# A change to a kernel

A Trainium2 kernel in raw Bass. Each change is traced through the code before it is run; then its result is given, and at the end why.

## The inputs

The reference program's inputs, by name, type and shape:

~~~text
x: float32 [3125, 256]
src: int32 [50000]
dst: int32 [50000]
edge_type_8: int32 [50000]
edge_weight: float32 [50000]
L0_gnn_weight: float32 [256, 256]
L0_gnn_bias: float32 [256]
L1_gnn_weight: float32 [8, 256, 256]
L1_gnn_bias: float32 [256]
~~~

## The kernel

This version passes the check below. Parts that the changes do not touch are left out, as marked.

~~~python
import concourse.bass as bass
from concourse import mybir
from contextlib import ExitStack
def gnn_kernel(nc, x, src, dst, etype, ew, w0, b0, w1, b1, out):
    f32, i32 = mybir.dt.float32, mybir.dt.int32
    bf16, f16, f32r = mybir.dt.bfloat16, mybir.dt.float16, mybir.dt.float32r
    ALU = mybir.AluOpType
    ACT = mybir.ActivationFunctionType
    ds = bass.ds
    P = 128
    N, D = x.shape
    E = src.shape[0]
    R = w1.shape[0]
    KC = D // P
    NB = -(-N // P)
    NFULL = N // P
    NREST = N - NFULL * P
    NP = NB * P
    EP = 125
    EC = E // EP
    CH = 2
    CCS = (200, 200, 110, 135, 155)
    NS = len(CCS)
    CC = max(CCS)
    G = 5
    OFF = [sum(CCS[0 if s < CH else CH:s]) for s in range(NS)]
    TGS = [-(-EP * c // P) for c in CCS]
    TS = [tg + NB - 1 for tg in TGS]
    T, TG = max(TS), max(TGS)
    MS = [sum(TS[:s]) for s in range(NS + 1)]
    GS = [sum(TGS[:s]) for s in range(NS + 1)]
    FR = 4
    SR = FR * G
    LAG = 4
    AH = 5
    OR = 10
    RF = 4
    RING = 4
    RR = 32
    ENDING = 20
    EARLY, SOON = 30, 45
    assert EP * EC == E and sum(CCS[:CH]) == EC == sum(CCS[CH:])
    assert all(c % G == 0 and EP * c % P and tg % RF == 0 and t % LAG == 0 and P < t <= 2 * P and RR < tg < 256
               for c, tg, t in zip(CCS, TGS, TS))
    BEHIND = (0, 8, 3, 3, 3)
    def at_step(m, c):
        if m == 1:
            return c * EARLY // SOON if c < SOON else EARLY + (c - SOON) * (TS[m] - ENDING - EARLY) // (CCS[m + 1] - SOON)
        return c * (TS[m] - ENDING) // CCS[m + 1]
    def columns_at(m, t):
        return [c for c in range(CCS[m + 1]) if at_step(m, c) == t]
    def every(m):
        return 4 if TS[m] > 190 else 2
    def chain(m):
        return every(m) * NB
    def place_step(m, j):
        first, last = chain(m) + 24, TS[m] - ENDING - 7
        return first + j * (last - first) // (PAIRS - 1)
    TU = 5
    SG = 8
    HR = 2
    TAIL = 28
    G1 = R // 2
    CP = 130
    CQ = CCS[0] - CP
    FIRST = [4 + 4 * b for b in range(NB)]
    FAST = 32
    def middle_on_vector(c):
        return c // G % 2 == 1
    assert CP % G == 0 and FIRST[-1] + 25 <= CP and NB == TU * TU and FAST % RF == 0 and FAST + NB <= P
    def last_apart(s):
        return s == NS - 1
    def begins(s, k):
        return EP * CCS[s] * k // (NB - 1 if last_apart(s) else NB)
    def ends(s, k):
        return TS[s] if k == NB - 1 else begins(s, k + 1) // P + k + 1
    ENDED = [ends(NS - 1, k) for k in range(NB)]
    READY = [ends(CH - 1, k) for k in range(NB)]
    NEED = [[t - min(k for k in range(NB) if t < ends(s, k)) for t in range(TS[s])] for s in range(NS)]
    assert all(0 <= b - a <= 1 for n in NEED for a, b in zip(n, n[1:])) and all(n[-1] == tg - 1 for n, tg in zip(NEED, TGS))
    RANK_UNIT = 32768
    Q = 32
    PARTS = ((0, RANK_UNIT), (Q, P), (2 * Q, 1))
    KP = 3 * Q
    OTHER = 2.0 ** 20
    PAIRS = (NB + 1) // 2
    XP = ((0, 6), (6, 12), (12, 18), (18, NFULL))
    HELD = 20
    NSF = (5, 5, 2, 2, 2)
    EPS = 1e-5
    KEY_LOW = 16
    table0 = nc.dram_tensor("table0", [NP, D], f32, kind="Internal").ap()
    table1 = nc.dram_tensor("table1", [R * NP, D], f32, kind="Internal").ap()
    tables = (table0, table1)
    scattered = nc.dram_tensor("scattered", [P * T, 2], f32, kind="Internal").ap()
    back_rows = scattered.rearrange("(p t) k -> p (t k)", p=P)
    def col0(s):
        return CP + sum(CCS[1:s]) if s else 0
    ctx = ExitStack()
    with ctx:
        def sb(name, shape, dt=f32):
            return ctx.enter_context(nc.sbuf_tensor(name, shape, dt))
        at = {}
        def sb_under(name, shape, dt=f32):
            at[name] = -(-nc.sbuf_base // 32) * 32
            return sb(name, shape, dt)
        def sb_over(under, name, shape, dt, off=0):
            return nc.alloc_sbuf_tensor_at(name, shape, dt, offset=at[under] + off)
        def sem(name):
            return ctx.enter_context(nc.semaphore(name))
# ... lines 111 to 143 left out
        lo16 = [sb(f"lo16_{k}", [EP, CC], f16) for k in range(2)]
        assert 2 * max(CCS[CH:]) <= EC and max(CCS[CH:]) <= CCS[0]
        hi32 = [sb_over(f"ew_part{2 * k}", f"hi32_{k}", [EP, CCS[0]], f32) for k in range(2)]
        lo32 = [sb_over(f"ew_part{1 + k}", f"lo32_{k}", [EP, EC - CCS[0]], f32, off=k * CCS[0] * 4) for k in range(2)]
# ... lines 148 to 192 left out
        before = sb_over("rows", "before", [P, P], f32, off=HELD * D * 4)
# ... lines 194 to 207 left out
        rows1 = sb_over("w1_hi", "rows1", [P, RR, D], f32)
        assert RR * D * 4 == 2 * KC * R * D * 4 and at["w1_sb"] == at["w1_hi"] + KC * R * D * 4
        done = rows0[:, 0:NB, :]
        oh_m = sb("oh_m", [P, OR, P])
# ... lines 212 to 221 left out
        bank = [ctx.enter_context(nc.psum_tensor(f"bank{i}", [P, 512], f32)) for i in range(8)]
        SB = (0, 1, 6)
        RANK = bank[7]
        def bank_h0(k):
            return bank[(5, 3)[k % 2]][:, 0:D].rearrange("p (k n) -> p k n", k=KC)
        def bank_t0(k):
            return bank[(4, 2)[k % 2]][:, 0:D]
        def ring_of(s):
            return (oh_p0, oh_f0) if s < CH else (oh_p, oh_f)
        def sorted_field(s, k):
            return bank[SB[k // 2]][:, k % 2 * TS[s]:(k % 2 + 1) * TS[s]]
        transposed = bank[1][:, 0:D].rearrange("p (k n) -> p k n", k=KC)
        def steps_of(s, h):
            return min(P, TS[s] - h * P)
        def index_steps(s, h):
            return bank[SB[0]][0:steps_of(s, h), h * P:(h + 1) * P]
        def index_tiles(s):
            return bank[SB[0]][:, 2 * P:2 * P + TGS[s]]
        def ring_rows(s):
            return rows1 if s >= CH else rows0
        def table_bank(q):
            return bank[5 + q % 2]
        def totals(s):
            return RANK[0:KP, 0:CCS[s]]
        def place_bank(s, j):
            return (bank[2] if s == 0 and j % 2 else RANK)[0:EP, :]
        def column(k):
            return RANK[0:KP, 320 + k:321 + k]
        def message_bank(m, t):
            pair = t // 2 + (MS[m] - MS[CH] if m >= CH else 0) // 2
            return bank[2 + pair % (3 if m == 1 else 4)][:, t % 2 * D:(t % 2 + 1) * D]
        def message_ring(m, t):
            if m in (1, CH) and t < RING:
                return RING
            return 6 if m == 1 else 2 * RING
# ... lines 257 to 329 left out
            def edges(a):
                return a.rearrange("(p c) -> p c", p=EP)
# ... lines 332 to 379 left out
        def _(pool):
# ... lines 381 to 403 left out
            def gathers(s, table):
# ... lines 405 to 408 left out
                for t in range(TGS[s]):
                    g = GS[s] + t
                    if s == 0 and t == FAST:
                        pool.wait_ge(s_index, 1)
                    if t % RF == 0:
                        before_t, m = t + RF - 1 - RR, s
                        if before_t < 0 and s not in (0, CH):
                            before_t, m = before_t + TGS[s - 1], s - 1
                        if before_t >= 0:
# ... lines 418 to 435 left out
            def mean(b):
                nc.scalar.activation(x1_sb[:, b, :], x_sb[:, b, :], ACT.Identity, scale=-1.0 / D,
                                     accum_out=st_mean[:, b:b + 1]).then_inc(s_stats[0], 1)
            def deviation(b):
                nc.scalar.activation(x1_sb[:, b, :], x_sb[:, b, :], ACT.Square, bias=st_mean[:, b:b + 1],
                                     accum_out=st_sq[:, b:b + 1]).then_inc(s_stats[0], 1)
# ... lines 442 to 493 left out
            def sort_group(s, c):
                scaled_fields(s, c // G, c // G % FR, c + (OFF[s] if s < CH else 0))
            def phase(m):
                for c in range(0, CCS[m + 1], G):
                    sort_group(m + 1, c)
# ... lines 499 to 545 left out
        def _(dve):
            steps = [0]
            def mark(ins):
                steps[0] += 1
                ins.then_inc(s_dve, 1)
            def settled():
                dve.wait_ge(s_dve, steps[0])
            def step(ins):
                mark(ins)
                settled()
            V = nc.vector
# ... lines 557 to 571 left out
            def chunk(a, s):
                return a[:, OFF[s]:OFF[s] + CCS[s]]
            def own(a, s):
                return a[:, 0:CCS[s]]
            def buckets(s):
                node = dst_i if s < CH else src_i
                step(V.tensor_scalar(own(tmp_i, s), chunk(node, s), 7, None, ALU.logical_shift_right))
                step(V.tensor_copy(own(bucket, s), own(tmp_i, s)))
            KEY_PIECES, POSITION_PIECES = 8, 7
# ... lines 581 to 607 left out
            def all_keys(s):
                for piece in range(KEY_PIECES):
                    keys(s, piece)
            def first_half(s):
                return pos_acc[:, 0:CCS[s]]
            def both_halves(s):
                return pos_acc[:, 0:2 * CCS[s]]
            def masks(s, b):
                V.tensor_scalar(mask[:, b * CCS[s]:(b + 1) * CCS[s]], own(bucket, s), iota_p[0:EP, b:b + 1], None,
                                ALU.is_equal).then_inc(s_mask, 1)
            def count_ahead(s, piece=None):
                if piece in (None, 0):
                    dve.wait_ge(s_total, s + 1)
                    step(V.tensor_copy(own(in_column, s), totals(s)))
                if piece in (None, 1):
                    step(V.tensor_tensor_scan(own(ahead, s), own(in_column, s), own(in_column, s), 0.0, ALU.add, ALU.max))
            def counts(s):
                return ahead[0:NB, CCS[s] - 1:CCS[s]]
# ... lines 626 to 639 left out
            def take_places(s, j):
                dve.wait_ge(s_places, j + (s * PAIRS + 1))
                dve.wait_ge(s_min, j + s * PAIRS)
                acc = first_half(s) if j == PAIRS - 1 else both_halves(s)
                V.tensor_tensor(acc, acc, place_bank(s, j)[:, 0:CCS[s] if j == PAIRS - 1 else 2 * CCS[s]],
                                ALU.min).then_inc(s_min, 1)
            def block_edges(s, piece=None):
                count_ahead(s, piece)
                if piece in (None, 2):
                    V.tensor_scalar(diag[:, :], ident_q[:, :], counts(s), None, ALU.mult).then_inc(s_diag, 1)
            def rank_chain(s, u):
                if 1 <= u <= 3:
                    block_edges(s, u - 1)
                if u == 5:
                    order_keys(s, 0)
                if u == 8:
                    order_keys(s, 1)
                if 12 <= u <= 17:
                    begin_blocks(s, u - 12)
                if u in (21, 22):
                    step_tiles(s, u - 21)
# ... lines 661 to 691 left out
                    V.scalar_tensor_tensor(col_end[0:NB, :], begin_end[:, 1:2], 1.0, col_rank[0:NB, :], ALU.add, ALU.add)
                    step(V.tensor_scalar(at_rank[:, :], iota_p[0:NB, 0:NB], col_rank[0:NB, 0:1], None, ALU.is_equal))
                    step(V.tensor_scalar(ended[:, 0:TS[s]], iota_t16[0:NB, 0:TS[s]], col_start[0:NB, 0:1], None, ALU.is_ge))
                    V.scalar_tensor_tensor(ended[:, 0:TS[s]], iota_t16[0:NB, 0:TS[s]], col_end[0:NB, 0:1], ended[:, 0:TS[s]],
                                           ALU.is_ge, ALU.subtract).then_inc(s_ended, 1)
            def step_tiles(s, piece=None):
                k, n_steps = s % 3, TS[s]
                if piece in (None, 0):
                    dve.wait_ge(s_tilerow, s + 1)
                    V.tensor_scalar(tile_off[k][:, 0:n_steps], RANK[0:1, 0:n_steps], -float(D), float((NB - 1) * D), ALU.mult, ALU.min)
                    V.tensor_tensor(step_tile[:, 0:n_steps], iota_t16[0:1, 0:n_steps], RANK[0:1, T:T + n_steps], ALU.add)
                    for h in range(2):
                        n = steps_of(s, h)
                        last = V.tensor_scalar(tile_col[0:n, h:h + 1], RANK[0:n, 2 * T + h:2 * T + h + 1], part[0:n, 0:1],
                                               float(h * P), ALU.add, ALU.add)
                    if s in (CH - 1, NS - 1):
                        row, off = (done_row, done_off) if s == NS - 1 else (ready_row, ready_off)
                        V.tensor_scalar(row[:, :], RANK[0:1, 448:448 + NB], float(P), None, ALU.mult)
                        V.tensor_scalar(off[:, :], RANK[0:1, 448:448 + NB], float(D), None, ALU.mult)
                    step(last)
                if piece in (None, 1):
                    step(V.tensor_scalar(slot_off[k][:, 0:n_steps], step_tile[:, 0:n_steps], float(GS[s]), None, ALU.add))
                    for h in range(2):
                        n = steps_of(s, h)
                        V.tensor_scalar(at_tile[s % 2][0:n, h, 0:TGS[s]], iota_t16[0:n, 0:TGS[s]], tile_col[0:n, h:h + 1], None,
                                        ALU.is_equal)
                    step(V.tensor_scalar(slot_off[k][:, 0:n_steps], slot_off[k][:, 0:n_steps], RR - 1, D.bit_length() - 1,
                                         ALU.bitwise_and, ALU.logical_shift_left))
                    V.sem_inc(s_tileoff, 1)
            def positions(s, piece):
                n = CCS[s]
                as_i = own(tmp_i, s)
                as_f, _, tile_f, rank_f = (own(a, s) for a in scratch)
                tile_i, rank_i = (own(scratch[k], s).bitcast(i32) for k in (0, 1))
                settled()
                if piece == 0:
                    dve.wait_ge(s_min, (s + 1) * PAIRS)
                    mark(V.tensor_tensor(as_f, pos_acc[:, 0:n], pos_acc[:, n:2 * n], ALU.min))
                elif piece == 1:
                    mark(V.tensor_scalar(as_i, as_f, OTHER, None, ALU.add))
                elif piece == 2:
                    V.tensor_scalar(tile_i, as_i, 7, 255, ALU.logical_shift_right, ALU.bitwise_and)
                    mark(V.tensor_scalar(rank_i, as_i, RANK_UNIT.bit_length() - 1, None, ALU.logical_shift_right))
                elif piece == 3:
                    V.tensor_copy(tile_f, tile_i)
                    mark(V.tensor_copy(rank_f, rank_i))
                elif piece == 4:
                    mark(V.tensor_scalar(as_i, as_i, P - 1, None, ALU.bitwise_and))
                elif piece == 5:
                    mark(V.tensor_tensor(own(pos_t[s % 2], s), tile_f, rank_f, ALU.add))
                else:
                    step(V.tensor_copy(own(pos_p[s % 2], s), as_i))
                    V.sem_inc(s_positions, 1)
            def all_positions(s):
                for piece in range(POSITION_PIECES):
                    positions(s, piece)
            group_of = [EP, P, G]
            def over_places(a, c):
                return a[:, c:c + G].rearrange("p (m g) -> p m g", m=1).broadcast_to(group_of)
            def sort_fields(s, c, group, r):
                places, into = ring_of(s)
                dve.wait_ge(s_sortfree, c + (G + col0(s)))
                V.tensor_tensor(places[:, r, :, :], iota_g16[0:EP, :, :], over_places(pos_p[s % 2], c),
                                ALU.is_equal).then_inc(s_ohp, 1)
                if s < CH:
                    dve.wait_ge(s_ohp, group + col0(s) // G + 1)
                    V.tensor_tensor(into[0][:, r, :, :], places[:, r, :, :], over_places(hi16[s % 2], c), ALU.mult)
                    V.tensor_tensor(into[1][:, r, :, :], places[:, r, :, :], over_places(lo16[s % 2], c), ALU.mult)
                if s == 0:
                    V.tensor_tensor(into[2][:, r, :, :], places[:, r, :, :], over_places(ew16[0], c), ALU.mult)
                    if middle_on_vector(c):
                        V.tensor_tensor(into[3][:, r, :, :], places[:, r, :, :], over_places(ew16[1], c), ALU.mult)
            def sort_tile(s, c):
                V.tensor_scalar(oh_t[:, c % SR, 0:TS[s]], iota_t16[0:EP, 0:TS[s]], pos_t[s % 2][:, c:c + 1], None,
                                ALU.is_equal).then_inc(s_sortready, 1)
            def steps_wide(a, s):
                return a[:, 0:TS[s]]
            def decode_index(s):
                q = s % 2
                dec_i, dec_j = (steps_wide(dec[k], s).bitcast(i32) for k in (0, 1))
                dec_f, dec_g = steps_wide(dec[2], s), steps_wide(dec[3], s)
                dve.wait_ge(s_sorted, s + 1)
                step(V.tensor_copy(dec_g, sorted_field(s, 0)))
                step(V.scalar_tensor_tensor(dec_f, dec_g, float(KEY_LOW * P), sorted_field(s, 1), ALU.mult, ALU.add))
                if s == 0:
                    dve.wait_ge(s_back, 16)
                    step(V.tensor_tensor(dec_f, dec_f, back[:, :, 0], ALU.add))
                step(V.tensor_copy(dec_i, dec_f))
                step(V.tensor_scalar(dec_j, dec_i, 7, None, ALU.logical_shift_right))
                V.tensor_scalar(steps_wide(idx[q], s).bitcast(f32), dec_j, -float(KEY_LOW), 0.0, ALU.add,
                                ALU.max).then_inc(s_idxstep, 1)
            def turn_index(s):
                dve.wait_ge(s_idxturned, s + 1)
                for h in range(2):
                    last = V.tensor_copy(idx_T[0:steps_of(s, h), h, :], index_steps(s, h))
                last.then_inc(s_idxT, 1)
            def fast_index():
                dve.wait_ge(s_fastturned, 1)
                V.tensor_copy(idx_T[:, 0, :], index_steps(0, 0)).then_inc(s_fastT, 1)
                dve.wait_ge(s_fasttile, 1)
                V.tensor_copy(idx[0][:, 0:FAST], index_tiles(0)[:, 0:FAST]).then_inc(s_fast, 1)
                dve.wait_ge(s_idxturned, 1)
                V.tensor_copy(idx_T[0:steps_of(0, 1), 1, :], index_steps(0, 1)).then_inc(s_idxT, 1)
            def tile_index(s):
                lo = 0 if s else FAST
                dve.wait_ge(s_idxtile, s + 1)
                V.tensor_copy(idx[s % 2][:, lo:TGS[s]], index_tiles(s)[:, lo:]).then_inc(s_index, 1)
            def decode_local(s):
                q = s % 2
                dec_i, dec_k = (steps_wide(dec[k], s).bitcast(i32) for k in (0, 3))
                dec_f, dec_g = steps_wide(dec[2], s), steps_wide(dec[3], s)
                at, weight = steps_wide(local[q], s), steps_wide(ew_s[q], s)
                step(V.tensor_scalar(dec_k, dec_i, P - 1, None, ALU.bitwise_and))
                step(V.tensor_copy(at, dec_k))
                step(V.tensor_scalar(dec_g, dec_f, 0.0, -2.0 * P, ALU.is_equal, ALU.mult))
                step(V.tensor_tensor(at, at, dec_g, ALU.add))
                if s < CH:
                    step(V.tensor_copy(dec_g, sorted_field(s, 2)))
                    step(V.tensor_tensor(dec_g, dec_g, sorted_field(s, 3), ALU.add))
                    step(V.tensor_tensor(weight, dec_g, sorted_field(s, 4), ALU.add))
                if s == 0:
                    step(V.tensor_tensor(weight, weight, back[:, :, 1], ALU.add))
                V.sem_inc(s_decoded, 1)
            def one_hot(s, t):
                slot = (MS[s] + t) % OR
                if s < CH:
                    V.tensor_scalar(oh_m[:, slot, :], iota_p[:, :], local[s % 2][:, t:t + 1],
                                    ew_s[s % 2][:, t:t + 1], ALU.is_equal, ALU.mult).then_inc(s_ohm, 1)
                else:
                    V.tensor_scalar(oh_m[:, slot, :], iota_p[:, :], local[s % 2][:, t:t + 1], None,
                                    ALU.is_equal).then_inc(s_ohm, 1)
            def offsets(s, t):
                _, got = nc.values_load_multi_w_load_instructions(
                    tile_off[s % 3][0:1, t:t + LAG], engines=[mybir.EngineType.DVE], min_val=0,
                    max_val=(NB - 1) * D, skip_runtime_bounds_check_because="step_tiles() clamps them")
                return got
            def accumulate(s, off, t):
                acc = (x1_sb if s < CH else agg1)[:, :, :].rearrange("p b d -> p (b d)")
                dve.wait_ge(s_acc, MS[s] + t + 1)
                V.tensor_tensor(acc[:, ds(off, D)], acc[:, ds(off, D)], message_bank(s, t), ALU.add).then_inc(s_acc, 1)
            def steps_of_phase(m, side=None, summed=None, after=None):
                for t in range(TS[m]):
                    back = (m, t - LAG) if t >= LAG else (m - 1, TS[m - 1] - LAG + t) if m not in (0, CH) else None
                    if back and t % LAG == 0:
                        got = offsets(*back)
                    if back and t % 2 == 0:
                        dve.wait_ge(s_msg, MS[back[0]] + back[1] + 2)
                    if m + 1 < NS:
                        for c in columns_at(m, t):
                            if c % G == 0:
                                sort_fields(m + 1, c, c // G, c // G % FR)
                            sort_tile(m + 1, c)
                    if side:
                        side(t)
                    if t + AH < TS[m]:
                        one_hot(m, t + AH)
                    elif m + 1 < NS:
                        one_hot(m + 1, t + AH - TS[m])
                    if back:
                        accumulate(back[0], got[t % LAG], back[1])
                        if summed and back[0] == m:
                            summed(back[1] + 1)
                    if after:
                        after(t)
            def last_sums(m, summed=None):
                got = offsets(m, TS[m] - LAG)
                for u in range(LAG):
                    t = TS[m] - LAG + u
                    if u % 2 == 0:
                        dve.wait_ge(s_msg, MS[m] + t + 2)
                    accumulate(m, got[u], t)
                    if summed:
                        summed(t + 1)
            def rank_side(m, t):
                s, gap = m + 2, every(m)
                if t % gap == 1 and t // gap < NB:
                    masks(s, t // gap)
                if chain(m) <= t < chain(m) + 23:
                    rank_chain(s, t - chain(m))
                if 0 <= t - chain(m) - 26 < KEY_PIECES:
                    keys(s, t - chain(m) - 26)
                for j in range(PAIRS):
                    if t == place_step(m, j) + (3 if gap == 4 else 2):
                        take_places(s, j)
                if 0 <= t - (TS[m] - ENDING - 3) < POSITION_PIECES:
                    positions(s, t - (TS[m] - ENDING - 3))
            def next_side(m, t):
                u = t - (TS[m] - ENDING)
                s = m + 1
                if u == BEHIND[s] + (3 if s < CH else 2):
                    decode_index(s)
                if u == (13 if s < CH else 9):
                    turn_index(s)
                if u == (14 if s < CH else 11):
                    decode_local(s)
                if u == (16 if s < CH else 13):
                    tile_index(s)
            def both_sides(m):
                def side(t):
                    if m + 2 < NS:
                        rank_side(m, t)
                    if m + 1 < NS:
                        next_side(m, t)
                return side
            def phase(m):
                if m + 2 < NS:
                    buckets(m + 2)
                steps_of_phase(m, side=both_sides(m))
            dve.wait_ge(s_dst, 16)
            buckets(0)
            for b in range(NB):
                masks(0, b)
            iota_q = iota_q16[0:NB, 0:3, :].rearrange("p a q -> p (a q)")
            step(V.tensor_scalar(ident_q[:, :], iota_q, part[0:NB, 0:1], None, ALU.is_equal))
            block_edges(0)
            order_keys(0)
            begin_blocks(0)
            dve.wait_ge(s_edges, 48)
            all_keys(0)
            for j in range(PAIRS):
                take_places(0, j)
            all_positions(0)
            scattered_cols = slice(CP, CCS[0])
            V.tensor_copy(pay[:, :, 1], ew_f[:, scattered_cols])
            V.scalar_tensor_tensor(pay[:, :, 0], hi16[0][:, scattered_cols], float(KEY_LOW * P),
                                   lo16[0][:, scattered_cols], ALU.mult, ALU.add)
            V.scalar_tensor_tensor(place[:, :], pos_p[0][:, scattered_cols], float(T), pos_t[0][:, scattered_cols],
                                   ALU.mult, ALU.add).then_inc(s_pay, 1)
            step(V.tensor_copy(ew16[0][:, :], ew_f[:, :]))
            V.tensor_copy(ew_part[0][:, :], ew16[0][:, :])
            step(V.tensor_tensor(ew_f[:, :], ew_f[:, :], ew16[0][:, :], ALU.subtract))
            step(V.tensor_copy(ew16[1][:, :], ew_f[:, :]))
            V.tensor_copy(ew_part[1][:, :], ew16[1][:, :])
            V.tensor_tensor(ew_part[2][:, :], ew_f[:, :], ew16[1][:, :], ALU.subtract).then_inc(s_ewpart, 1)
            dve.wait_ge(s_std[0], 1)
            step(V.reciprocal(rstd[:, :], st_std[:, :]))
            step(V.tensor_tensor(shift[:, :], st_mean[:, :], rstd[:, :], ALU.mult))
            V.sem_inc(s_norm[0], 1)
            def rank_part(c):
                if c == 1:
                    step_tiles(0)
                if c == 2:
                    buckets(1)
                if 3 <= c < 3 + NB:
                    masks(1, c - 3)
                if c == 32:
                    block_edges(1)
                if c == 42:
                    order_keys(1)
                if c == 52:
                    begin_blocks(1)
                if c == 62:
                    step_tiles(1)
                if c >= 74 and (c - 74) % 4 == 0 and (c - 74) // 4 < PAIRS:
                    take_places(1, (c - 74) // 4)
            dve.wait_ge(s_const, 3)
            for c in range(CP):
                if c % G == 0:
                    sort_fields(0, c, c // G, c // G % FR)
                sort_tile(0, c)
                rank_part(c)
            decode_index(0)
            fast_index()
            decode_local(0)
            tile_index(0)
            for u in range(AH):
                one_hot(0, u)
            all_keys(1)
            all_positions(1)
            dve.wait_ge(s_x1, 32)
            phase(0)
            x1_flat = x1_sb[:, :, :].rearrange("p b d -> p (b d)")
            def table_part(t):
                if t in (4, 8):
                    k = t // 4 - 1
                    dve.wait_ge(s_whi, k + 1)
                    V.tensor_tensor(w1_lo[:, k, :, :], w1_sb[:, k, :, :], w1_hi[:, k, :, :].bitcast(f32),
                                    ALU.subtract).then_inc(s_wlo, 1)
                for k in range(NB):
                    if t == READY[k] + LAG:
                        _, (off,) = nc.values_load_multi_w_load_instructions(
                            ready_off[0:1, k:k + 1], engines=[mybir.EngineType.DVE], min_val=0,
                            max_val=(NB - 1) * D,
                            skip_runtime_bounds_check_because="ready_off holds block numbers times D")
                        dve.wait_ge(s_acc, MS[1] + READY[k] + 1)
                        V.tensor_tensor(x1_flat[:, ds(off, D)], x1_flat[:, ds(off, D)], bias0[:, :],
                                        ALU.add).then_inc(s_biased, 1)
                        dve.wait_ge(s_biased, k + 1)
                        V.bn_stats(bn6[:, k, :], x1_flat[:, ds(off, D)]).then_inc(s_agg, 1)
                    if t == READY[k] + LAG + 1:
                        dve.wait_ge(s_agg, k + 1)
                        V.bn_aggr(mv[:, k, :], bn6[:, k, :]).then_inc(s_stats[1], 1)
                    if t == READY[k] + LAG + 6:
                        dve.wait_ge(s_std[1], k + 1)
                        V.reciprocal(rstd[:, k:k + 1], st_std[:, k:k + 1]).then_inc(s_recip, 1)
                    if t == READY[k] + LAG + 7:
                        dve.wait_ge(s_recip, k + 1)
                        V.scalar_tensor_tensor(shift[:, k:k + 1], mv[:, k, 0:1], -1.0, rstd[:, k:k + 1],
                                               ALU.mult, ALU.mult).then_inc(s_norm[1], 1)
                    if t == READY[k] + 19:
                        dve.wait_ge(s_hT[1], k + 1)
                        if k >= HR:
                            dve.wait_ge(s_mm[1], (k + 1 - HR) * G1)
                        V.tensor_tensor(hT_lo[:, k % HR, :, :], transposed, hT_hi[:, k % HR, :, :].bitcast(f32),
                                        ALU.subtract).then_inc(s_hlo, 1)
            dve.wait_ge(s_bias, 32)
            buckets(CH + 1)
            steps_of_phase(1, side=both_sides(1), after=table_part)
            last_sums(1)
            for t in range(TS[1], TS[1] + TAIL):
                table_part(t)
            for q in range(NB * G1 - SG, NB * G1):
                dve.wait_ge(s_stored1[q % SG], 16 * (q // SG + 1))
            V.tensor_copy(agg1[:, NB // 2:NB, :], bias1[:, :].rearrange("p (b d) -> p b d", b=1)
                          .broadcast_to([P, NB - NB // 2, D])).then_inc(s_agginit, 1)
            dve.wait_ge(s_agginit, 2)
            for m in range(CH, NS - 1):
                phase(m)
            agg_flat = agg1[:, :, :].rearrange("p b d -> p (b d)")
            def output(t):
                if t not in ENDED:
                    return
                k = ENDED.index(t)
                dve.wait_ge(s_acc, MS[NS - 1] + t + 1)
                if k < NB - 1:
                    _, (off,) = nc.values_load_multi_w_load_instructions(
                        done_off[0:1, k:k + 1], engines=[mybir.EngineType.DVE], min_val=0, max_val=(NB - 1) * D,
                        skip_runtime_bounds_check_because="done_off holds block numbers times D")
                    got, own = agg_flat[:, ds(off, D)], x1_flat[:, ds(off, D)]
                else:
                    got, own = agg1[:, k, :], x1_sb[:, k, :]
                V.scalar_tensor_tensor(done[:, k, :], got, 0.0, own, ALU.max, ALU.add).then_inc(s_final, 1)
            steps_of_phase(NS - 1, summed=output)
            last_sums(NS - 1, output)
        @block.tensor
        def _(pe):
            TE = nc.tensor
            pe.sem_inc(s_sortfree, SR)
            def count_block(s, b):
                if b == 0 and s:
                    pe.wait_ge(s_min, s * PAIRS)
                    pe.wait_ge(s_tileoff, s)
                pe.wait_ge(s_mask, s * NB + b + 1)
                last = TE.matmul(totals(s), tape[:, NB - 1 - b:NB - 1 - b + KP], mask[:, b * CCS[s]:(b + 1) * CCS[s]],
                                 start=(b == 0), stop=(b == NB - 1))
                if b == NB - 1:
                    last.then_inc(s_total, 1)
            def key_rows(s):
                pe.wait_ge(s_diag, s + 1)
                TE.matmul(RANK[0:NB, 208:208 + KP], ones[0:NB, 0:NB], diag[:, :], start=True,
                          stop=True).then_inc(s_keyrow, 1)
            def begin_blocks(s):
                pe.wait_ge(s_fewer, s + 1)
                kw = dict(start=True, stop=True)
                TE.matmul(column(0), lie_before[:, :], ones[0:NB, 0:1], **kw)
                TE.matmul(column(1), fewer[:, :], ones[0:NB, 0:1], **kw).then_inc(s_ordered, 1)
            def spread_places(s, j):
                bs = range(2 * j, min(2 * j + 2, NB))
                if j == 0:
                    pe.wait_ge(s_first, s + 1)
                    if s:
                        pe.wait_ge(s_tileoff, s + 1)
                    else:
                        pe.wait_ge(s_selw, 1)
                ahead_of = 2 if s == 0 else 1
                if j >= ahead_of:
                    pe.wait_ge(s_min, s * PAIRS + j + 1 - ahead_of)
                into, n_cols = place_bank(s, j), CCS[s]
                TE.matmul(into[:, 0:len(bs) * n_cols], rank_w[:, :], mask[:, bs[0] * n_cols:(bs[-1] + 1) * n_cols],
                          start=True, stop=False)
                for n, b in enumerate(bs):
                    last = TE.matmul(into[:, n * n_cols:(n + 1) * n_cols], sel_w[:, b, :], first16[:, 0:n_cols],
                                     start=False, stop=(n == len(bs) - 1))
                last.then_inc(s_places, 1)
            def step_tiles(s):
                pe.wait_ge(s_ended, s + 1)
                kw = dict(start=True, stop=True)
                TE.matmul(RANK[0:1, 0:TS[s]], part[0:NB, 0:1], ended[:, 0:TS[s]], **kw)
                TE.matmul(RANK[0:1, T:T + TS[s]], col_rank[0:NB, 0:1], ended[:, 0:TS[s]], **kw)
                for h in range(2):
                    n = steps_of(s, h)
                    TE.matmul(RANK[0:n, 2 * T + h:2 * T + h + 1], ended[:, h * P:h * P + n], col_rank[0:NB, 0:1], **kw)
                TE.matmul(RANK[0:1, 448:448 + NB], part[0:NB, 0:1], at_rank[:, :], **kw).then_inc(s_tilerow, 1)
            def turn_index(s):
                pe.wait_ge(s_idxstep, s + 1)
                steps = idx[s % 2][:, :].bitcast(f32)
                for h in range(2):
                    last = TE.transpose(index_steps(s, h), steps[:, h * P:h * P + steps_of(s, h)], ident[:, :])
                last.then_inc(s_idxturned, 1)
            def fast_index():
                pe.wait_ge(s_idxstep, 1)
                steps = idx[0][:, :].bitcast(f32)
                TE.transpose(index_steps(0, 0), steps[:, 0:P], ident[:, :]).then_inc(s_fastturned, 1)
                pe.wait_ge(s_fastT, 1)
                TE.matmul(index_tiles(0)[:, 0:FAST], idx_T[:, 0, :], at_tile[0][:, 0, 0:FAST], start=True,
                          stop=True).then_inc(s_fasttile, 1)
                pe.wait_ge(s_fast, 1)
                TE.transpose(index_steps(0, 1), steps[:, P:P + steps_of(0, 1)], ident[:, :]).then_inc(s_idxturned, 1)
            def tile_index(s):
                pe.wait_ge(s_idxT, s + 1)
                lo = 0 if s else FAST
                for h in range(2):
                    n = steps_of(s, h)
                    last = TE.matmul(index_tiles(s)[:, lo:], idx_T[0:n, h, :], at_tile[s % 2][0:n, h, lo:TGS[s]],
                                     start=(h == 0), stop=(h == 1))
                last.then_inc(s_idxtile, 1)
            def sort_edges(s, kind):
                for k in range(0, NSF[s], 2):
                    w = TS[s] * min(2, NSF[s] - k)
                    last = TE.matmul(bank[SB[k // 2]][:, 0:w], zeros16[0:EP, 0:P], zeros16[0:EP, 0:w],
                                     start=(kind == "open"), stop=(kind == "close"))
                if kind == "close":
                    last.then_inc(s_sorted, 1)
            def sort_column(s, c):
                pe.wait_ge(s_fieldready, c + (col0(s) + 1))
                pe.wait_ge(s_sortready, c + (col0(s) + 1))
                _, fields = ring_of(s)
                for k in range(NSF[s]):
                    last = TE.matmul(sorted_field(s, k), fields[k][:, c // G % FR, :, c % G], oh_t[:, c % SR, 0:TS[s]],
                                     start=False, stop=False)
                last.then_inc(s_sortfree, 1)
            rows_flat = [ring_rows(s)[:, :, :].rearrange("p r d -> p (r d)") for s in range(NS)]
            def slots(s, t):
                _, got = nc.values_load_multi_w_load_instructions(
                    slot_off[s % 3][0:1, t:t + LAG], engines=[mybir.EngineType.PE], min_val=0,
                    max_val=(RR - 1) * D, skip_runtime_bounds_check_because="step_tiles() masks them")
                return got
            def step_message(m, t, slot):
                pe.wait_ge(s_ohm, MS[m] + t + 1)
                if t == 0 or NEED[m][t] > NEED[m][t - 1]:
                    g = GS[m] + NEED[m][t]
                    pe.wait_ge(s_rows[g % RR], 16 * (g // RR + 1))
                if t % 2 == 0 and MS[m] + t >= message_ring(m, t):
                    pe.wait_ge(s_acc, MS[m] + t + 3 - message_ring(m, t))
                TE.matmul(message_bank(m, t), oh_m[:, (MS[m] + t) % OR, :], rows_flat[m][:, ds(slot, D)],
                          start=True, stop=True).then_inc(s_msg, 1)
            def phase(m, side=None):
                pe.wait_ge(s_decoded, m + 1)
                sort = m + 1 < NS
                if sort:
                    pe.wait_ge(s_index, m + 1)
                    sort_edges(m + 1, "open")
                for t in range(TS[m]):
                    if t % LAG == 0:
                        got = slots(m, t)
                    step_message(m, t, got[t % LAG])
                    if sort:
                        lag = BEHIND[m + 1]
                        for c in columns_at(m, t - lag):
                            sort_column(m + 1, c)
                        if t == TS[m] - ENDING + lag - 1:
                            sort_edges(m + 1, "close")
                        u = t - (TS[m] - ENDING)
                        if u == (11 if m + 1 < CH else 6):
                            turn_index(m + 1)
                        if u == (15 if m + 1 < CH else 10):
                            tile_index(m + 1)
                    if side:
                        side(t)
                    if m + 2 < NS:
                        ranks(m, t)
            def ranks(m, t):
                s, gap = m + 2, every(m)
                if t % gap == gap - 1 and t // gap < NB:
                    count_block(s, t // gap)
                if t == chain(m) + 4:
                    key_rows(s)
                if t == chain(m) + 9:
                    begin_blocks(s)
                if t == chain(m) + 18:
                    step_tiles(s)
                for j in range(PAIRS):
                    if t == place_step(m, j):
                        spread_places(s, j)
            pe.wait_ge(s_const, 1)
            for b in range(NB):
                count_block(0, b)
            key_rows(0)
            begin_blocks(0)
            for j in range(PAIRS):
                spread_places(0, j)
            pe.wait_ge(s_zero, 1)
            pe.wait_ge(s_w, 16)
            sort_edges(0, "open")
            pe.wait_ge(s_positions, 1)
            step_tiles(0)
            def table0_part(c):
                for b in range(NB):
                    if c == FIRST[b] + 4:
                        pe.wait_ge(s_h[0], b + 1)
                        if b > 1:
                            pe.wait_ge(s_hT[0], b - 1)
                        for j in range(KC):
                            last = TE.transpose(bank_h0(b)[:, j, :], h0[:, b % TU, j * P:(j + 1) * P], ident[:, :])
                        last.then_inc(s_tp[0], 1)
                    if c == FIRST[b] + 15:
                        pe.wait_ge(s_hT[0], b + 1)
                        if b > 1:
                            pe.wait_ge(s_staged, b - 1)
                        for j in range(KC):
                            last = TE.matmul(bank_t0(b), hT0[:, b % TU, j, :], w0_sb[:, j, :],
                                             start=(j == 0), stop=(j == KC - 1))
                        last.then_inc(s_mm[0], 1)
            for c in range(CP):
                sort_column(0, c)
                table0_part(c)
                if 4 <= c < 4 + NB:
                    count_block(1, c - 4)
                if c == 33:
                    key_rows(1)
                if c == 44:
                    begin_blocks(1)
                if c == 54:
                    step_tiles(1)
                if c >= 66 and (c - 66) % 4 == 0 and (c - 66) // 4 < PAIRS:
                    spread_places(1, (c - 66) // 4)
            sort_edges(0, "close")
            fast_index()
            tile_index(0)
            phase(0)
            def table_part(t):
                for k in range(NB):
                    if t == READY[k] + 13:
                        pe.wait_ge(s_h[1], k + 1)
                        if k:
                            pe.wait_ge(s_hlo, k)
                        for j in range(KC):
                            last = TE.transpose(transposed[:, j, :], h_ring[:, k % HR, j * P:(j + 1) * P], ident[:, :])
                        last.then_inc(s_tp[1], 1)
                    half = t - READY[k] - 18
                    if 0 <= half < G1 * KC:
                        g, j = divmod(half, KC)
                        q = k * G1 + g
                        if half == 0:
                            pe.wait_ge(s_hlo, k + 1)
                        if j == 0 and q >= 2:
                            pe.wait_ge(s_bankfree, q - 1)
                        for v, (h, w) in enumerate(((hT_hi, w1_hi), (hT_hi, w1_lo), (hT_lo, w1_hi))):
                            last = TE.matmul(table_bank(q)[:, :], h[:, k % HR, j, :],
                                             w[:, j, 2 * g:2 * g + 2, :].rearrange("p r d -> p (r d)"),
                                             start=(j + v == 0), stop=(j == KC - 1 and v == 2))
                        if j == KC - 1:
                            last.then_inc(s_mm[1], 1)
            pe.wait_ge(s_w, 16 * (1 + KC))
            phase(1, side=table_part)
            pe.wait_ge(s_wlo, KC)
            for t in range(TS[1], TS[1] + TAIL):
                table_part(t)
            for m in range(CH, NS):
                phase(m)
_INS = ['x', 'src', 'dst', 'edge_type_8', 'edge_weight', 'L0_gnn_weight', 'L0_gnn_bias', 'L1_gnn_weight', 'L1_gnn_bias']
_OUTS = [((3125, 256), 'float32')]
def kernel(**inputs):
    import numpy as _np
    import concourse.bacc as _bacc
    from concourse import mybir as _mybir
    from concourse.bass_utils import run_bass_kernel_spmd as _run
    nc = _bacc.Bacc("TRN2", target_bir_lowering=False, num_devices=1)
    arrays, args = {}, []
    for name in _INS:
        a = _np.ascontiguousarray(inputs[name])
        arrays[f"in_{name}_dram"] = a
        args.append(nc.dram_tensor(f"in_{name}_dram", a.shape, _mybir.dt.from_np(a.dtype), kind="ExternalInput").ap())
    for i, (shape, dtype) in enumerate(_OUTS):
        dt = _mybir.dt.from_np(_np.dtype(dtype))
        args.append(nc.dram_tensor(f"out_{i}_dram", shape, dt, kind="ExternalOutput").ap())
    gnn_kernel(nc, *args)
    r = _run(nc, [arrays], core_ids=[0])
    return r.results[0]["out_0_dram"]
~~~

## The check

Each version is built for the chip and then run in the instruction-level simulator with its race detector on. The run must end, and the outputs must be finite and agree with the reference within bounds. A version can fail by a data race, a semaphore race, a deadlock, NaN or inf, wrong values, a read of memory that it has not written, or a refusal by the build. The simulator fills memory that was never written with NaN and refuses most reads of bytes that still belong to an earlier tile.

## Change 1, to the kernel above

~~~diff
--- before.py
+++ after.py
@@ -864,8 +864,12 @@
                         summed(t + 1)
             def rank_side(m, t):
                 s, gap = m + 2, every(m)
-                if t % gap == 1 and t // gap < NB:
+                if m == 1 and t == LAG:
+                    buckets(s)
+                if t % gap == 1 and t // gap < NB and (m != 1 or t > gap):
                     masks(s, t // gap)
+                if m == 1 and t == gap:
+                    masks(s, 0)
                 if chain(m) <= t < chain(m) + 23:
                     rank_chain(s, t - chain(m))
                 if 0 <= t - chain(m) - 26 < KEY_PIECES:
@@ -882,10 +886,10 @@
                     decode_index(s)
                 if u == (13 if s < CH else 9):
                     turn_index(s)
-                if u == (14 if s < CH else 11):
+                if u == (14 if s < CH else 12):
+                    tile_index(s)
+                if u == (15 if s < CH else 14):
                     decode_local(s)
-                if u == (16 if s < CH else 13):
-                    tile_index(s)
             def both_sides(m):
                 def side(t):
                     if m + 2 < NS:
@@ -995,7 +999,6 @@
                         V.tensor_tensor(hT_lo[:, k % HR, :, :], transposed, hT_hi[:, k % HR, :, :].bitcast(f32),
                                         ALU.subtract).then_inc(s_hlo, 1)
             dve.wait_ge(s_bias, 32)
-            buckets(CH + 1)
             steps_of_phase(1, side=both_sides(1), after=table_part)
             last_sums(1)
             for t in range(TS[1], TS[1] + TAIL):
@@ -1144,7 +1147,7 @@
                         u = t - (TS[m] - ENDING)
                         if u == (11 if m + 1 < CH else 6):
                             turn_index(m + 1)
-                        if u == (15 if m + 1 < CH else 10):
+                        if u == (13 if m + 1 < CH else 9):
                             tile_index(m + 1)
                     if side:
                         side(t)
@@ -1152,7 +1155,9 @@
                         ranks(m, t)
             def ranks(m, t):
                 s, gap = m + 2, every(m)
-                if t % gap == gap - 1 and t // gap < NB:
+                if m == 1 and t == gap:
+                    count_block(s, 0)
+                if t % gap == gap - 1 and t // gap < NB and (m != 1 or t > gap):
                     count_block(s, t // gap)
                 if t == chain(m) + 4:
                     key_rows(s)
~~~

### Trace

1. The hunks in order.
 - `rank_side`, m == 1: `buckets(3)` moves in at t == LAG = 4, and `masks(3, 0)` moves from t = 1 to t = 4. Touches `tmp_i`, `bucket`, `mask`, `s_dve`, `s_mask`.
 - `next_side`: for s = 1, `tile_index` goes from u = 16 to 14 and `decode_local` from 14 to 15. For s >= 2, `tile_index` goes from 13 to 12 and `decode_local` from 11 to 14. Touches `idx`, `idx_T`, bank 0, banks 1 and 6 for s = 1, `dec`, `local`, `ew_s`, `s_index`, `s_decoded`.
 - `buckets(CH + 1)` before `steps_of_phase(1)` is removed.
 - PE `phase`: `tile_index` goes from u = 15 to 13 for s = 1, and from 10 to 9 for s >= 2.
 - PE `ranks`, m == 1: `count_block(3, 0)` goes from t = 3 to t = 4. Touches RANK (bank 7) and `s_mask`.

2. Constants. D = 256, NB = 25, and TGS = 196, 196, 108, 132, 152. Hence TS = 220, 220, 132, 156, 176, `every` is 4 for m = 0, 1 and 2 for m = 2, and ENDING = 20. CH + 1 = 3 equals m + 2 for m = 1, so the same section is bucketed.

3. Is every mask of section 3 made once and after its buckets? At t = 4 DVE issues `buckets(3)`, then tests `t % gap == 1` (4 % 4 = 0, false), then `masks(s, 0)`. At t = 1 the new clause `t > gap` blocks it. At t = 5, 5 // 4 = 1 gives `masks(3, 1)`; the last is t = 97, b = 24. PE: t = 3 is blocked, t = 4 counts block 0, t = 7 counts block 1, and t = 99 counts block 24. `start=(b == 0)` still opens the group and block 24 closes it. For m = 0 and m = 2 the clause `m != 1` is true, so their schedule is unchanged. `buckets` ends with `step(V.tensor_copy(own(bucket, s), ...))`, whose `settled()` wait covers the read by `masks(3, 0)`. The Trainium skill (VectorE: DVE Perf Modes) warns that a same-engine read-after-write needs a semaphore; that wait is one.

4. Does anything between the old and the new place of `buckets(3)` use `bucket` or `tmp_i`? DVE steps 0 to 3 of phase 1 do `sort_fields(2)`, `sort_tile(2)`, `one_hot` and `accumulate`. `sort_fields` reads `pos_p[0]`, and `sort_tile` reads `pos_t[0]`. The printed `tmp_i` user `positions(2)` ran at t = 197..203 of phase 0, ending in `step`. `masks(2, b)` had all been consumed long before. `rank_chain(3)` begins at t = 100, and `keys(3)` at 126. Closed in the printed code.

5. Can `masks(3, 0)` overwrite `mask` while PE reads it for section 2? The last readers are `spread_places(2, j)`, each ending in `last.then_inc(s_places, 1)`. `take_places(2, 12)` waits `s_places` >= 12 + 2*13 + 1 = 39 at t = 196 of phase 0, on DVE itself. That precedes the write in DVE order.

6. RANK reuse by `count_block(3, 0)`: it waits `s_min` >= 39 (three sections of 13) and `s_tileoff` >= 3, both of which are incremented in phase 0. The wait `s_mask` >= 3*25 + 1 = 76 is met exactly by `masks(3, 0)`. Increments stay in block order with one producer, so a count cannot be met by another block's mask.

7. Could the wait at PE t = 4 close a cycle? DVE before its side at t = 4 waits `s_msg` >= MS[1] + 0 + 2, that is PE messages 0 and 1. It also waits for `s_sortfree` in `sort_fields(2, c)`: with `c*30//45`, c = 5 falls at t = 3, and its threshold is 10 + col0(2), while SR = 20 was given at the start; the count is short of nothing from section 2. `table_part(4)`, which waits `s_whi`, comes after the side. PE at t = 4 needs `s_ohm` for step 4, issued at DVE step 219 of phase 0. `s_acc` at t = 4 needs MS[1] + 4 + 3 - 6 or -ring; `message_ring(1, 4)` is 6, giving MS[1] + 1, the sum of step 0. DVE makes that sum at t = 4, after the masks and before `table_part`, waiting only on messages 0 and 1. No cycle.

8. Registers: `offsets(1, 0)` is loaded at t = 4 before the side and used after it. `buckets` adds tensor instructions and waits only.

9. New handshake for s = 1 (m = 0). PE closes the sort at u = 7. DVE decodes at u = 11, and PE turns at u = 11 on `s_idxstep`. DVE copies at u = 13 on `s_idxturned`. PE tile matmul at u = 13 waits `s_idxT` >= 2, given by DVE at u = 13. DVE copies the tile at u = 14 on `s_idxtile`, from PE u = 13. What else holds PE by then? At u = 12, `s_acc` >= MS + t + 3 - 8, the sum of step u = 6, made by DVE at u = 10. DVE at u = 14 first waits for messages u = 10 and 11. All links point backward.

10. For s >= 2. DVE decodes at u = 3 + 2 = 5; PE turns at 6; DVE copies at 9; PE tile at 9; DVE tile at 12. PE at u = 8 in phase 1 has ring 6: it needs the sum of step u = 4, made by DVE at u = 8. DVE at u = 9 waits only for PE u = 6. Fine.

11. Phase 1 has a link pointing forward: PE `table_part` at READY[k] + 18 waits `s_hlo` >= k + 1, which DVE gives at READY[k] + 19. So could a DVE side wait at step t + 1 need PE beyond its own side at t? The moved DVE wait at u = 12 needs PE u = 9, and PE issues `tile_index` before `side(t)`. Three steps of slack. The moved masks wait on nothing from PE. Closed.

12. Is `decode_local` late for `one_hot(s, 0)`? The first next-section one-hot is issued when t + AH = TS[m], which is u = 15. In `steps_of_phase`, `side(t)` runs before the one-hot. For s = 1 `decode_local` is at u = 15 in that side, and its last write of `weight` goes through `step`. So `local[1]` and `ew_s[1]` are complete. For s >= 2 it is at u = 14. This is the tightest spot; the line order `if side: side(t)` closes it.

13. Does the earlier tile work destroy what `decode_local` still reads? It reads `dec[0]`, `dec[2]` and, for s = 1, `sorted_field(1, 2..4)`. SB puts fields 2, 3 in bank 1 and 4 in bank 6. The turn and tile results live in bank 0: columns 0..255, then 256..451 for TGS = 196. `tile_index` and `turn_index` write `idx` and `idx_T`, not `dec`. During phase 0 the messages use banks 2 to 5. Banks 1 and 6 are next written in phase 1, after `pe.wait_ge(s_decoded, m + 1)`. For s >= 2 only `dec` is read. `positions` pieces run at u = -3..3, before decoding at u = 5, so a shared scratch would not matter either.

14. Bank 0 conflicts. PE's tile matmul waits for `s_idxT`, after DVE has read both step halves. DVE's read waits for `s_idxtile`. PE's next write there is `sort_edges(m + 1, "open")`, behind `s_index`. The Trainium skill (PSUM) asks for such semaphore guards by bank, and each pair has one. Overwriting `idx[s % 2]` follows PE's transposes through the turned, copied, tiled chain.

15. Gathers can begin sooner since `s_index` comes earlier. Part of `gathers` is left out. Its printed slot guard is by `before_t` with RR = 32, and the increment of `s_index` is still on the copy that writes `idx`, so a wait for it still covers that copy. Each of `s_index` and `s_decoded` keeps one increment per section, from DVE. Nothing printed makes one stand for the other: PE waits for both wherever `phase` opens a sort, and the last phase reads no index on PE.

16. Weighing. No operand or shape is new, and no space is added. The riskiest access is `one_hot(1, 0)` reading `local[1]` and `ew_s[1]` in the same DVE step that now decodes them; the side-before-one-hot order and the `step` waits close it. The remaining doubt is in left-out users of `bucket`, `tmp_i`, `s_decoded` and the gathers. The forecast is a pass.

Verdict before the run: it passes the check (chance of passing: 92 in 100).

### Result

The version passed the check.

## Why change 1 passed

A near version read memory that it had not written, or went out of bounds:

~~~text
RuntimeError: Attempt to read data for sbuf tensor local1 (id: 102) accessed memory that's uninitialized
~~~

From that version to this one:

~~~diff
--- before.py
+++ after.py
@@ -887,7 +887,7 @@
                 if u == (13 if s < CH else 9):
                     turn_index(s)
-                if u == (15 if s < CH else 12):
+                if u == (14 if s < CH else 12):
                     tile_index(s)
-                if u == (16 if s < CH else 14):
+                if u == (15 if s < CH else 14):
                     decode_local(s)
             def both_sides(m):
@@ -1148,5 +1148,5 @@
                         if u == (11 if m + 1 < CH else 6):
                             turn_index(m + 1)
-                        if u == (14 if m + 1 < CH else 9):
+                        if u == (13 if m + 1 < CH else 9):
                             tile_index(m + 1)
                     if side:
~~~

The tightest place is the first use of section 1's decoded steps. In phase 0, TS = 220 and ENDING = 20, so `elif m + 1 < NS: one_hot(m + 1, t + AH - TS[m])` first fires at t = 215, which is u = 15. `one_hot(1, 0)` reads `local[1]` and `ew_s[1]`. `if u == (15 if s < CH else 14): decode_local(s)` fires in that same trip, and `side(t)` stands above the one-hot. Its writes go through `step(...)`, whose wait completes them before the read.

The near version has `u == (16 if s < CH else 14)`. `one_hot(1, 0)` is then issued one trip before `decode_local(1)`, the first writer of `local[1]`. The message names exactly that tensor: `sbuf tensor local1 ... uninitialized`. Sections 2 to 4 decode at u = 14 in both versions, one trip before their first one-hot at u = 15.

The earlier tile work keeps its order: the PE matmul at u = 13 waits on `s_idxT` from DVE's u = 13, and DVE's copy at u = 14 waits on `s_idxtile`. The deciding rule, write before first read in DVE program order with a completed wait, comes from the code and the message.

The trace in hindsight. The forecast was right. Step 12 decided it: it placed the first next-section one-hot at u = 15, called this the tightest spot, and closed it with `side(t)` standing before the one-hot and the `step` waits. The near version's message confirms that margin. Recounted and right: TS, the 39 and 76 thresholds, and the u values of the handshakes. Steps 7, 9 and 10 each name the sum behind an `s_acc` threshold one step too late. `accumulate` waits for `MS[s] + t + 1` before its own increment, so `s_acc` stands one above the number of sums made. In step 7, MS[1] + 1 is the last sum of section 0, made at DVE t = 3. In step 9 the sum needed is that of u = 5, made at u = 9, and in step 10 that of u = 3, made at u = 7. Each true link lies one step earlier, so the finding of no cycle stands. Step 15 rested partly on left-out lines of `gathers`, and step 4 on left-out users of `bucket` and `tmp_i`. The pass settles both doubts for the simulator only; the chip was not run.

To carry over. When a producer is moved later in a software-pipelined loop, compute the exact trip of its first consumer from the lookahead (here TS[m] - AH), and if the two share a trip, check which call stands first and that the writes are waited for.
